# A change to a kernel

A Trainium2 kernel in raw Bass. Each change is traced through the code before it is run; then its result is given, and at the end why.

## The inputs

The reference program's inputs, by name, type and shape:

~~~text
x: float32 [6250, 128]
src: int32 [100000]
dst: int32 [100000]
edge_attr_32: float32 [100000, 32]
edge_weight: float32 [100000]
L0_gnn_W1: float32 [128, 128]
L0_gnn_b1: float32 [128]
L0_gnn_W2: float32 [128, 1]
L0_gnn_b2: float32 [1]
L0_gnn_W4: float32 [128, 128]
L0_gnn_b4: float32 [128]
L1_gnn_W0: float32 [128, 128]
L1_gnn_b0: float32 [128]
L1_gnn_W1: float32 [128, 128]
L1_gnn_b1: float32 [128]
L1_gnn_attention: float32 [2, 4, 32]
L1_gnn_scale: float32 [2, 4, 32]
L1_gnn_offset: float32 [2, 4, 32]
L2_gnn_Wq: float32 [128, 128]
L2_gnn_bq: float32 [128]
L2_gnn_Wk: float32 [128, 128]
L2_gnn_bk: float32 [128]
L2_gnn_Wv: float32 [128, 128]
L2_gnn_bv: float32 [128]
L2_gnn_We: float32 [32, 8]
L2_gnn_be: float32 [8]
L2_gnn_Wo: float32 [128, 128]
L2_gnn_bo: float32 [128]
L2_gnn_ln1_g: float32 [128]
L2_gnn_ln1_b: float32 [128]
L2_gnn_W1: float32 [128, 512]
L2_gnn_b1: float32 [512]
L2_gnn_W2: float32 [512, 128]
L2_gnn_b2: float32 [128]
L2_gnn_ln2_g: float32 [128]
L2_gnn_ln2_b: float32 [128]
L3_gnn_W1: float32 [128, 128]
L3_gnn_a_src1: float32 [4, 32]
L3_gnn_a_dst1: float32 [4, 32]
L3_gnn_b1: float32 [128]
L3_gnn_W2: float32 [128, 128]
L3_gnn_a_src2: float32 [4, 32]
L3_gnn_a_dst2: float32 [4, 32]
L3_gnn_b2: float32 [128]
~~~

## The kernel

This version passes the check below. Parts that the changes do not touch are left out, as marked.

~~~python
import concourse.bass as bass
from concourse import mybir
from contextlib import ExitStack
F32 = mybir.dt.float32
I32 = mybir.dt.int32
BF16 = mybir.dt.bfloat16
ALU = mybir.AluOpType
ACT = mybir.ActivationFunctionType
AX = mybir.AxisListType
N = 6250
E = 100000
D = 128
P = 128
CH = 784
EP = P * CH
B = 14
NG = CH // B
IT = NG // 2
NB = 49
NP = NB * P
KB = 7
KG = NB // KB
LASTV = E - (P - 1) * CH
ROWS = N - (NB - 1) * P
BIG = 1e30
BQ = EP // P
HEADS = [1, 4, 8, 4, 4]
HD1 = [129, 33, 17, 33, 33]
FW = [h * d for h, d in zip(HEADS, HD1)]
GW = [257, 136, 264, 136, 136]
VO = [128, 0, 128, 0, 0]
SW = [129, 136, 144, 136, 136]
ZW = [128, 0, 128, 4, 4]
GMAX, SMAX = max(GW), max(SW)
BIAS = ["L0_gnn_b1", "L0_gnn_W2", "L0_gnn_b4", "L1_gnn_b0", "L1_gnn_b1", "att", "scale0", "scale1",
        "offset0", "offset1", "L2_gnn_bq", "L2_gnn_bk", "L2_gnn_bv", "L2_gnn_bo", "L2_gnn_ln1_g",
        "L2_gnn_ln1_b", "L2_gnn_b2", "L2_gnn_ln2_g", "L2_gnn_ln2_b", "L3_gnn_b1", "L3_gnn_b2",
        "L3_gnn_a_src1", "L3_gnn_a_dst1", "L3_gnn_a_src2", "L3_gnn_a_dst2"]
class Steps:
    def __init__(self, sem, start=0):
        self.sem, self.base, self.k, self.it, self.per = sem, start, 0, None, 0
    def loop(self, it, per):
        self.it, self.per, self.k = it, per, 0
    def close(self, turns):
        assert self.k == self.per, (str(self.sem), self.k, self.per)
        self.base += turns * self.per
        self.it, self.k = None, 0
    def add(self, by=1):
        if self.it is None:
            self.base += by
        else:
            self.k += by
    def value(self):
        return self.base if self.it is None else self.it * self.per + (self.base + self.k)
def build(nc, a, out):
    with ExitStack() as ctx:
        def sb(name, shape, dt=F32):
            return ctx.enter_context(nc.sbuf_tensor(name, shape, dt))
        def sem(name):
            return ctx.enter_context(nc.semaphore(name))
        def dram(name, shape, dt=F32):
            return nc.dram_tensor(name, shape, dt, kind="Internal").ap()
# ... lines 63 to 76 left out
        rows = sb("rows", [P, 2 * B * GMAX])
        dstf = sb("dstf", [P, 2, B, D])
        sums = sb("sums", [P, 2 * B * SMAX])
        msg = sb("msg", [P, B * max(FW)])
        ebuf = sb("ebuf", [P, 8 * CH])
        X = sb("X", [P, NB, D])
# ... lines 83 to 93 left out
        bias = sb("bias", [P, len(BIAS), D])
# ... lines 95 to 98 left out
        WA = [sb(f"WA{p}", [P, 256 if p < 3 else 136]) for p in range(5)]
# ... lines 100 to 111 left out
        cg = sb("cg", [P, 2, B])
# ... lines 113 to 116 left out
        df = sb("df", [P, 8 * (B + 1)])
        ex = sb("ex", [P, 8 * (B + 1)])
        wt = sb("wt", [P, 2, B])
# ... lines 120 to 125 left out
        fixr = sb("fixr", [P, SMAX])
# ... lines 127 to 173 left out
        LB = CH // 7
        lowT = aflat[0:LB, o + 2 * CH:o + 2 * CH + 7 * P].rearrange("r (b c) -> r b c", b=7)
        ntile = B * P
        def hot(at, w):
            half = B * w // 2
            return rows[:, at:at + half].bitcast(BF16).rearrange("p (b w) -> p b w", b=B)
        def hot_turned(at, w):
            half = B * w // 2
            return rows[:, at:at + half].bitcast(BF16).rearrange("p (w b) -> p w b", b=B)
        hotL = [hot_turned(s * ntile // 2, P) for s in range(2)]
        same = [hot(ntile + s * ntile // 2, P) for s in range(2)]
        hotH = [hot_turned(2 * ntile + s * (B * NB // 2), NB) for s in range(2)]
        hotT = [sums[:, s * ntile:(s + 1) * ntile].rearrange("p (b w) -> p b w", b=B) for s in range(2)]
        cell = msg[:, 0:(B + 1) * NB].rearrange("p (b w) -> p b w", w=NB)
        picked = msg[:, (B + 1) * NB:(2 * B + 1) * NB].rearrange("p (b w) -> p b w", w=NB)
        sorted3 = rows[:, 0:CH * 3].rearrange("p (c k) -> p c k", k=3)
        chunkf = ebuf[:, 7 * CH + 4 * P:7 * CH + 4 * P + 8]
        psT = ctx.enter_context(nc.psum_tensor("psT", [P, 1024], F32))
        psM = ctx.enter_context(nc.psum_tensor("psM", [P, 4, 512], F32))
        psX = ctx.enter_context(nc.psum_tensor("psX", [P, 1024], F32))
        psMf = psM[:, :, :].rearrange("p a b -> p (a b)")
        mm256 = psMf[:, 0:KB * 256].rearrange("p (b d) -> p b d", d=256)
        mmX = psX[:, 0:KB * D].rearrange("p (b d) -> p b d", d=D)
        loaded = sem("loaded")
        attr_ready = sem("attr_ready")
        zeroed = sem("zeroed")
        slim_zeroed = sem("slim_zeroed")
        zero_tile = sem("zero_tile")
        pool_const = sem("pool_const")
        consts = sem("consts")
        dst_saved = sem("dst_saved")
        sampled = sem("sampled")
        samples_in = sem("samples_in")
# ... lines 207 to 240 left out
        msg_ready = sem("msg_ready")
        hold_step = sem("hold_step")
        acc_step = sem("acc_step")
# ... lines 244 to 263 left out
        dst_used = sem("dst_used")
        attr_landed = [sem(f"attr_landed{s}") for s in range(2)]
        attr_turned = sem("attr_turned")
        attr_copied = sem("attr_copied")
        ebias_done = sem("ebias_done")
        ebias_kept = sem("ebias_kept")
        scores_ready = sem("scores_ready")
        weights_ready = sem("weights_ready")
# ... lines 272 to 308 left out
        outp = sem("outp")
        def bb(name):
            return BIAS.index(name)
        def grp(it):
            return bass.ds(it * KB, KB)
        LOADS = 8 + len(BIAS) + 3 + 12 + 4
        block = ctx.enter_context(nc.Block())
        XS = [1, 1, 1, 3, 1, 0]
        ZW6 = ZW + [0]
        NAC = [0, 2, 2, 3, 1, 2]
        KD = [3, 23, 19, 32, 14, 16]
        MSG_PARTS = [1, 5, 9, 13]
        KE = [8, 18, 20, 18, 18]
        @block.sync
        def _(sp):
            n = [0]
            def load(dst_ap, src_ap):
                sp.dma_start(dst_ap, src_ap).then_inc(loaded, 16)
                n[0] += 1
            for q, by in ((search_used, 1), (nrow_used, 1), (group_over, 1), (n_stage, 1), (tab_saved, 16), (dtab_saved, 16),
                          (rows_used, 2), (sums_saved[0], 16), (sums_saved[1], 16),
                          (dst_used, 1), (attr_turned, 2), (attr_copied, 1), (ebias_done, 1), (ebias_kept, 1),
                          (hist_used, 2), (built, 2), (place_used, 2)):
                sp.sem_inc(q, by)
            sp.wait_ge(zero_tile, 5)
            load(dsti[0:P - 1, :], a["dst"][0:(P - 1) * CH].rearrange("(p c) -> p c", c=CH))
            load(dsti[P - 1:P, 0:LASTV], a["dst"][(P - 1) * CH:E].rearrange("(p c) -> p c", p=1))
            load(X[:, 0:NB - 1, :], a["x"][0:(NB - 1) * P, :].rearrange("(b p) d -> p b d", p=P))
            load(X[0:ROWS, NB - 1, :], a["x"][(NB - 1) * P:N, :])
            load(src[0:P - 1, 0:CH], a["src"][0:(P - 1) * CH].rearrange("(p c) -> p c", c=CH))
            load(src[P - 1:P, 0:LASTV], a["src"][(P - 1) * CH:E].rearrange("(p c) -> p c", p=1))
            load(ew[0:P - 1, :], a["edge_weight"][0:(P - 1) * CH].rearrange("(p c) -> p c", c=CH))
            load(ew[P - 1:P, 0:LASTV], a["edge_weight"][(P - 1) * CH:E].rearrange("(p c) -> p c", p=1))
            for k, name in enumerate(BIAS):
# ... lines 343 to 392 left out
            for s in range(2):
                sp.wait_ge(sort_out[s], 16 * B * IT)
            sp.dma_start(rows[:, 0:CH * 3], by_src.rearrange("(p c) k -> p (c k)", c=CH)).then_inc(sorted_in, 16)
            sp.wait_ge(ends1_copied, 1)
            sp.dma_start(ends_src.rearrange("(b p) o -> b (p o)", p=P), endT).then_inc(ends1_saved, 16)
            tab = Steps(n_stage, 1)
            for ph in range(6):
                if ph < 5:
                    with sp.Fori(0, KG) as it:
# ... lines 402 to 404 left out
                        sp.dma_start(table[ph].rearrange("(b p) w -> p b w", p=P)[:, grp(it), :],
                                     stage[:, 0:KB * GW[ph]].rearrange("p (b w) -> p b w", b=KB)).then_inc(tab_saved, 16)
                        if ZW[ph]:
                            sp.dma_start(dst_table[ph].rearrange("(b p) w -> p b w", p=P)[:, grp(it), :],
                                         zst[:, 0:KB * ZW[ph]].rearrange("p (b w) -> p b w", b=KB)).then_inc(dtab_saved, 16)
                    tab.close(KG)
                else:
# ... lines 412 to 425 left out
                if ZW[ph]:
# ... lines 427 to 429 left out
                    sp.wait_ge(scattered, 16 * NB * done)
                    sp.dma_start(view[:, 0, :], zrow[:, 0:ZW[ph]]).then_inc(zfirst_out, 16)
                    sp.wait_ge(zfirst_out, 16 * done)
                    if ZW[ph] == 4:
                        sp.wait_ge(tab_saved, 16 + 16 * KG * (ph + 1))
                        sp.wait_ge(dtab_saved, 16 + 16 * KG * done)
                        sp.dma_start(rows[:, 0:CH * 4], view.rearrange("p c d -> p (c d)")).then_inc(slim_in, 16)
                if ZW[ph] == D:
                    q = 1 + [0, 2].index(ph) * NG
                    with sp.Fori(0, IT) as it:
                        for s in range(2):
                            g = it * 2 + s
                            sp.wait_ge(dst_used, g + q)
                            sp.dma_start(dstf[:, s, :, :].rearrange("p b d -> p (b d)"),
                                         view[:, bass.ds(g * B, B), :].rearrange("p b d -> p (b d)")).then_inc(dst_landed[s], 16)
                if ph == 1:
                    sp.wait_ge(attr_ready, 32)
                    with sp.Fori(0, IT) as it:
                        for s in range(2):
                            g = it * 2 + s
                            sp.wait_ge(attr_turned, g + 1)
                            at = bass.ds(g * (B * 32), B * 32)
                            sp.dma_start(attr[0:P - 1, s, :], a["edge_attr_32"][0:(P - 1) * CH, :].rearrange("(p c) d -> p (c d)", c=CH)[:, at]).then_inc(attr_landed[s], 16)
                            sp.dma_start(attr[P - 1:P, s, :], attr_tail.rearrange("(p c) d -> p (c d)", p=1)[:, at]).then_inc(attr_landed[s], 16)
        @block.gpsimd
        def _(pool):
# ... lines 456 to 479 left out
            def scatter_turn(it, first=False):
                for s in range(2):
                    g = it * 2 + s
                    pool.wait_ge(place_ready, g + 1)
                    pool.sem_inc(pool_turn, 1)
                    for j in range(B):
                        pool.indirect_dma_start(by_src[:, :], bass.IndirectOffsetOnAxis(ap=place[:, s, j:j + 1], axis=0),
                                                payload[:, s, j, :], None).then_inc(sort_out[s], 16)
                    if s or not first:
                        pool.wait_ge(sort_out[1 - s], (it + s) * (16 * B))
                        pool.sem_inc(place_used, 1)
# ... lines 491 to 507 left out
            def gather_sums(p):
                nix.add()
                pool.wait_ge(last_staged, nix.value())
                pool.sem_inc(pool_turn, 1)
                pool.wait_ge(nrow_used, used.value())
                pool.sem_inc(pool_turn, 1)
                for b in range(KB):
                    pool.indirect_dma_start(nrow[:, b * SW[p]:(b + 1) * SW[p]], None, states[p][:, :],
                                            bass.IndirectOffsetOnAxis(ap=last_idx[:, b:b + 1], axis=0)).then_inc(nrow_in, 16)
                used.add()
# ... lines 518 to 591 left out
        def _(pe):
            def turn(blocks, src_of):
                for b in range(blocks):
                    last = pe.transpose(psT[:, b * P:(b + 1) * P], src_of(b), ident[:, :])
                return last
# ... lines 597 to 621 left out
            def prefixes(s):
                for i in range(B):
                    for k in range(2):
                        lo = max(i, 7 * k)
                        if lo < 7 * k + 7:
                            m = pe.matmul(psM[:, k, (lo - 7 * k) * NB:7 * NB].rearrange("p (c w) -> p c w", w=NB), hotL[s][:, :, i],
                                          hotH[s][:, :, i].unsqueeze(1).to_broadcast([P, 7 * k + 7 - lo, NB]),
                                          start=(i == 0), stop=(i == 7 * k + 6))
                m.then_inc(prefix_done, 1)
            def rank_turn(it, last=False):
                for s in range(2):
                    g = it * 2 + s
                    pe.wait_ge(cell_ready, g + 1)
                    for j in range(B):
                        t = psX[:, j // 7 * 512 + j % 7 * NB:j // 7 * 512 + (j % 7 + 1) * NB]
                        pe.matmul(t, hotT[s][:, j, :], cell[:, j, :], start=True, stop=False)
                        m = pe.matmul(t, same[s][:, j, :], hotH[s][:, :, j], start=False, stop=True)
                    m.then_inc(ranks_done, 1)
                    if not (last and s):
                        pe.wait_ge(built, g + 4)
                        prefixes(1 - s)
# ... lines 643 to 662 left out
            for ph in range(5):
# ... lines 664 to 714 left out
                if ph == 1:
                    with pe.Fori(0, IT) as it:
                        for s in range(2):
# ... lines 718 to 720 left out
                            for q in range(4):
                                w = P if q < 3 else 64
                                m = pe.transpose(psT[0:w, q * P:(q + 1) * P], attr[:, s, q * P:q * P + w], ident[:, :])
                            m.then_inc(attr_turned, 1)
                            pe.wait_ge(attr_copied, g + 2)
                            pe.wait_ge(ebias_kept, g + 1)
                            for q in range(4):
                                w = P if q < 3 else 64
                                m = pe.matmul(psX[:, q * 32:q * 32 + w // 4], attrT[0:w, q * P:(q + 1) * P], Web[0:w, 0:w // 4],
                                              start=True, stop=True)
                            m.then_inc(ebias_done, 1)
                H, F, d1 = HEADS[ph], FW[ph], HD1[ph]
                last = sums[:, (B + B - 1) * SW[ph]:2 * B * SW[ph]]
                pe.wait_ge(sums_ready, NG * (ph + 1))
                if ph == 0:
                    pe.matmul(psX[:, 0:F], chains[0][:, :], last[:, 0:F], start=True, stop=True).then_inc(st_carry, 1)
                    continue
                pe.wait_ge(st_diag, ph)
# ... lines 739 to 751 left out
        def _(act):
            step = Steps(act_step)
            act.wait_ge(lowT_done, 1)
            act.activation(lowT[:, 0:4, :].rearrange("r b c -> r (b c)"), psT[0:LB, 0:512], ACT.Copy)
            act.activation(lowT[:, 4:7, :].rearrange("r b c -> r (b c)"), psT[0:LB, 512:7 * P], ACT.Copy).then_inc(lowT_copied, 1)
            used = Steps(search_used, 1)
            act.wait_ge(coarse_done, 1)
            with act.Fori(0, KG) as it:
                used.loop(it, 1)
                act.wait_ge(search_used, used.value())
                act.sem_inc(act_step, 1)
                act.activation(last_idx[:, :], crsi[:, grp(it)], ACT.Copy).then_inc(search_idx, 1)
                used.add()
            used.close(KG)
            act.wait_ge(endsT_ready, 1)
            act.activation(endT, psT[0:NB, 0:P], ACT.Copy).then_inc(ends_copied, 1)
            act.wait_ge(index_ready, 1)
            act.wait_ge(ends1_T, 1)
            act.activation(endT, psT[0:NB, 0:P], ACT.Copy).then_inc(ends1_copied, 1)
            act.wait_ge(order_ready, 1)
            t = Steps(n_t)
            aq = Steps(n_act)
            ff = Steps(n_ff)
            for ph in range(6):
                def turned():
                    t.add()
                    act.wait_ge(n_t, t.value())
                    act.activation(xT[:, 0:512], psT[:, 0:512], ACT.Copy)
                    act.activation(xT[:, 512:KB * P], psT[:, 512:KB * P], ACT.Copy).then_inc(n_xT, 1)
                def call(o_ap, i_ap, f, **kw):
                    aq.add()
                    act.wait_ge(n_act, aq.value())
                    act.activation(o_ap, i_ap, f, **kw).then_inc(n_actd, 1)
                def root(k, n, e):
                    call(small[:, k, 0:n], small[:, k, 0:n], ACT.Sqrt, scale=n / (KB * D), bias=eps[:, e:e + 1])
                def sums_index(g):
                    act.activation(last_idx[:, :], nidx[:, 2 if ph == 2 else 0, grp(g)], ACT.Copy).then_inc(last_staged, 1)
                def features(g):
                    if ph:
# ... lines 791 to 798 left out
                    if ph == 3:
# ... lines 800 to 802 left out
                        for half in range(2):
                            for c in range(2):
                                for q in range(2):
                                    ff.add()
                                    act.wait_ge(n_ff, ff.value())
                                    act.activation(hT[:, half * 2 + c, q * 448:(q + 1) * 448], psM[:, c * 2 + q, 0:448], ACT.Gelu,
                                                   scale=1.0, bias=b1c[:, half * 2 + c:half * 2 + c + 1]).then_inc(n_gelu, 1)
                        root(1, KB, 0)
                        root(1, KB, 0)
# ... lines 812 to 818 left out
                    if ph in (1, 2, 3):
                        act.activation(X[:, grp(g), :], t1[:, :, 0:D], ACT.Copy).then_inc(n_kept, 1)
                def tables(g, ahead=False):
                    if ph == 1:
                        root(1, 28, 1)
                    if ph in (0, 2, 4) or ph == 3 and ahead:
                        act.wait_ge(group_over, g + (1 + KG * [0, 2, 3, 4].index(ph)))
                        act.sem_inc(act_step, 1)
                        act.activation(first_idx[:, :], nidx[:, 1, grp(g)], ACT.Copy).then_inc(first_staged, 1)
                if ph:
                    sums_index(0)
# ... lines 830 to 843 left out
                H, d1, F, W = HEADS[ph], HD1[ph], FW[ph], SW[ph]
                act.wait_ge(rows_used, 2 + ph * NG)
                source = src1 if ph == 1 else src
                for s in range(2):
                    act.activation(idx[:, s, :], source[:, s * B:(s + 1) * B], ACT.Copy).then_inc(idx_staged, 1)
                with act.Fori(0, IT) as it:
                    for s in range(2):
                        g = it * 2 + s
                        if ph == 1:
                            act.wait_ge(attr_turned, g + 3)
                            act.sem_inc(act_step, 1)
                            act.activation(attrT[:, 0:3 * P], psT[:, 0:3 * P], ACT.Copy)
                            act.activation(attrT[0:64, 3 * P:4 * P], psT[0:64, 3 * P:4 * P], ACT.Copy).then_inc(attr_copied, 1)
                        act.wait_ge(scores_ready, g + (1 + ph * NG))
                        if ph == 0:
                            act.activation(ex[:, s * B:(s + 1) * B], ex[:, s * B:(s + 1) * B], ACT.Exp, scale=-1.0, bias=b2b[:, 0:1]).then_inc(gate_ready, 1)
                            act.wait_ge(weights_ready, g + 1)
                            act.sem_inc(act_step, 1)
                            for j in range(B):
                                at = (s * B + j) * GW[0] + D
                                m = act.activation(msg[:, j * F:(j + 1) * F], rows[:, at:at + F], ACT.Copy, scale=wt[:, s, j:j + 1])
                                if j in MSG_PARTS[:-1]:
                                    m.then_inc(msg_ready, 1)
                            m.then_inc(rows_used, 1)
                        else:
                            n = H * (B + 1)
                            act.activation(ex[:, 0:n], df[:, 0:n], ACT.Exp).then_inc(weights_ready, 1)
                        act.wait_ge(rows_used, g + (3 + ph * NG))
                        act.sem_inc(act_step, 1)
                        act.activation(idx[:, s, :], source[:, bass.ds((g + 2) * B, B)], ACT.Copy).then_inc(idx_staged, 1)
                        act.wait_ge(sums_ready, g + (1 + ph * NG))
                        act.dma_start(states[ph][0:EP, :].rearrange("(p c) w -> p c w", c=CH)[:, bass.ds(g * B, B), :].rearrange("p b w -> p (b w)"),
                                      sums[:, s * B * W:(s + 1) * B * W]).then_inc(sums_saved[s], 16)
                if ph == 0:
                    continue
                act.wait_ge(st_diff, ph)
                act.activation(dflat[:, 1024:1024 + H * P], dflat[:, 1024:1024 + H * P], ACT.Exp).then_inc(st_exp, 1)
                act.wait_ge(st_turn, ph)
                for k in range(H // 4):
                    m = act.activation(dflat[:, 2048 + k * 512:2048 + (k + 1) * 512], psM[:, 2 + k, :], ACT.Copy)
                m.then_inc(st_copy, 1)
                act.wait_ge(fix_pair, ph)
                act.activation(fixm[:, 2:4, 0:H], fixm[:, 0:2, 0:H], ACT.Exp).then_inc(fix_exp, 1)
        @block.vector
        def _(dve):
            st = Steps(dve_step)
            def link(ins):
                ins.then_inc(dve_step, 1)
                st.add()
                dve.wait_ge(dve_step, st.value())
            def note(ins):
                ins.then_inc(dve_step, 1)
                st.add()
            def tell(ins, steps):
                ins.then_inc(steps.sem, 1)
                steps.add()
                dve.wait_ge(steps.sem, steps.value())
            def tt(o_, a_, b_, op):
                return dve.tensor_tensor(o_, a_, b_, op)
            def ts(o_, a_, s1, op0, s2=None, op1=None):
                if op1 is None:
                    return dve.tensor_scalar(o_, a_, s1, None, op0)
                return dve.tensor_scalar(o_, a_, s1, s2, op0, op1)
            def cp(o_, a_):
                return dve.tensor_scalar(o_, a_, 1.0, None, ALU.mult)
            def stt(o_, a_, s_, b_, op0, op1):
                return dve.scalar_tensor_tensor(o_, a_, s_, b_, op0, op1)
            def red(o_, a_, op=ALU.add):
                return dve.tensor_reduce(o_, a_, AX.X, op)
# ... lines 913 to 930 left out
            link(ts(tA, ident[:, :], dstF[:, 0:1], ALU.mult))
            dve.tensor_scalar(tB, ident[:, :], dstF[:, CH - 1:CH], None, ALU.mult).then_inc(diag_ready, 1)
            link(dve.tensor_copy(chunkf[:, 0:1], fixi[:, 0:1]))
            link(dve.tensor_copy(fixi[:, 0:1], dstF[:, 0:1]))
            dve.tensor_scalar(fixi[:, 1:2], dstF[:, 0:1], 1.0, None, ALU.add).then_inc(first_ready, 1)
            link(dve.memset(cont[:, 0:1], 0.0))
            link(tt(cont[:, 1:CH], dstF[:, 1:CH], dstF[:, 0:CH - 1], ALU.is_equal))
            link(dve.tensor_copy(colf[:, :], coli))
            def chain_masks(k, first, last):
                link(stt(chains[k][:, :], psX[:, 0:P], last, tmpm, ALU.is_equal, ALU.mult))
                link(stt(fars[k][:, :], psX[:, P:2 * P], first, tmp2, ALU.is_equal, ALU.mult))
                link(ts(fars[k][:, :], fars[k][:, :], -1.0, ALU.add, BIG, ALU.mult))
# ... lines 943 to 964 left out
            GS = NG // KG
            use = Steps(search_used, 1)
            with dve.Fori(0, KG) as it:
                use.loop(it, 1)
                st.loop(it, KB - 1)
                for k in range(GS):
# ... lines 971 to 973 left out
                    tt(hotL[s], lowb[:, ce].unsqueeze(1).to_broadcast([P, P, B]), numbers, ALU.is_equal)
                    tt(hotH[s], highb[:, ce].unsqueeze(1).to_broadcast([P, NB, B]), numbers[:, 0:NB, :], ALU.is_equal).then_inc(hist_ready, 1)
                dve.wait_ge(search_rows, it * (16 * KB) + 16 * KB)
                for b in range(KB):
# ... lines 978 to 985 left out
            dve.wait_ge(hist_done, 1)
            dve.tensor_copy(cnt, psM[:, 0, 0:NB]).then_inc(base_asked, 1)
            dve.wait_ge(base_asked, 1)
            dve.wait_ge(base_sums, 1)
            link(dve.tensor_tensor_scan(incl, ones[:, 0:NB], psX[:, 64:64 + NB], 0.0, ALU.mult, ALU.add))
            link(tt(incl, incl, psX[:, 64:64 + NB], ALU.subtract))
            dve.tensor_tensor(base, incl, psX[:, 0:NB], ALU.add).then_inc(base_ready, 1)
            dve.wait_ge(base_ready, 1)
            def build(g, it1, s):
                ce = bass.ds(g * B, B)
                link(cp(lowg[:, :], lowf[:, ce]))
                tt(hotL[s], lowb[:, ce].unsqueeze(1).to_broadcast([P, P, B]), numbers, ALU.is_equal)
                tt(hotH[s], highb[:, ce].unsqueeze(1).to_broadcast([P, NB, B]), numbers[:, 0:NB, :], ALU.is_equal)
                dve.wait_ge(low_landed[s], it1 * 16 + 16)
                ts(hotT[s], dstf[:, s, :, :], nodef[:, 0:1], ALU.is_equal)
                for j in range(B):
                    m = stt(same[s][:, j, :], dstf[:, s, j, :], lowg[:, j:j + 1], tmpm, ALU.is_equal, ALU.mult)
                m.then_inc(built, 1)
                dve.wait_ge(built, g + 3)
            def place_turn(it, last=False):
                for s in range(2):
# ... lines 1007 to 1025 left out
                    link(red(spot[:, :], picked))
                    cp(place[:, s, :], spot[:, :]).then_inc(place_ready, 1)
                    dve.wait_ge(place_ready, g + 1)
            dve.wait_ge(hist_used, 2 * IT + 2)
# ... lines 1030 to 1050 left out
            link(tt(chunkf[:, 1:2], fixr[:, 0:1], chunkf[:, 0:1], ALU.min))
            dve.tensor_scalar(fixi[:, 1:2], chunkf[:, 1:2], -1.0, None, ALU.add).then_inc(index_ready, 1)
            dve.wait_ge(index_ready, 1)
            dve.wait_ge(sorted_in, 16)
# ... lines 1055 to 1064 left out
            link(ts(tA, ident[:, :], cslast[:, 0:1], ALU.mult))
            dve.tensor_scalar(tB, ident[:, :], cslast[:, 1:2], None, ALU.mult).then_inc(diag1_ready, 1)
            dve.tensor_tensor(endf, base, cnt, ALU.add).then_inc(ends1_ready, 1)
            dve.wait_ge(ends1_ready, 1)
# ... lines 1069 to 1074 left out
            link(tt(chunkf[:, 1:2], fixr[:, 0:1], chunkf[:, 0:1], ALU.min))
            dve.tensor_scalar(fixi[:, 2:3], chunkf[:, 1:2], -1.0, None, ALU.add).then_inc(order_ready, 1)
            dve.wait_ge(order_ready, 1)
            dve.wait_ge(zeroed, 16 * NG)
            dve.wait_ge(attr_ready, 32)
            aq = Steps(n_act)
# ... lines 1081 to 1091 left out
            def bcol(name):
                return bias[:, bb(name), :].unsqueeze(1).to_broadcast([P, KB, D])
            def h4(ap, h):
                return ap.rearrange("p b (h d) -> p b h d", h=h)
            def sm(k, h):
                return small[:, k, 0:KB * h].rearrange("p (b h) -> p b h", h=h)
            def ask(ins):
                ins.then_inc(n_act, 1)
                aq.add()
                ad.add()
                dve.wait_ge(n_actd, ad.value())
            def norm(t, tmp, h, o_, last=None):
                n = D // h
                full = [P, KB, h, n]
# ... lines 1106 to 1108 left out
                link(tt(h4(tmp, h), h4(t, h), h4(t, h), ALU.mult))
                ask(red(sm(1, h), h4(tmp, h)))
                link(dve.reciprocal(sm(1, h), sm(1, h)))
                m = tt(h4(o_, h), h4(t, h), sm(1, h).unsqueeze(3).to_broadcast(full), ALU.mult)
                if last is None:
                    link(m)
                else:
                    tell(m, last)
            nscat = 0
            for ph in range(6):
                if ph < 5:
                    st4 = stage[:, 0:KB * GW[ph]].rearrange("p (b w) -> p b w", b=KB)
                    if ph == 0:
                        link(dve.memset(st4[:, :, 256:257], 1.0))
                    elif ph == 2:
                        link(dve.memset(h4(st4[:, :, D:GW[2]], 8)[:, :, :, 16:17], 1.0))
                    else:
                        link(dve.memset(h4(st4[:, :, 0:132], 4)[:, :, :, 32:33], 1.0))
                if ph > 0:
                    R = nrow[:, 0:KB * SW[ph - 1]].rearrange("p (b w) -> p b w", b=KB)
                    H, d1, F = HEADS[ph - 1], HD1[ph - 1], FW[ph - 1]
                def features(g, first=False, between=None):
                    Xg = X[:, grp(g), :]
                    Ag = aux[:, grp(g), 0:D]
                    if not first and ph < 5:
                        dve.wait_ge(n_t, tn.value())
                    if ph in (1, 2, 3) and not first or ph in (2, 3, 4) and first:
                        dve.wait_ge(n_kept, kp.value())
                    kp.add(int(ph in (1, 2, 3)))
# ... lines 1138 to 1213 left out
                    def spread_free():
                        dve.wait_ge(dtab_saved, g * 16 + (16 + 16 * KG * nscat))
                        dve.wait_ge(group_over, g + (1 + KG * nscat))
# ... lines 1217 to 1269 left out
                n = H * (B + 1)
                def hb(ap):
                    return ap[:, 0:n].rearrange("p (h b) -> p h b", h=H)
                if ZW[ph] == 4:
                    dve.wait_ge(slim_in, 16 * (ph - 2))
                    z = rows[:, 0:CH * 4].rearrange("p (c h) -> p c h", h=4)
                    for h in range(4):
                        m = dve.tensor_tensor_scan(ebuf[:, h * CH:(h + 1) * CH], cont[:, :], z[:, :, h], 0.0, ALU.mult, ALU.add)
                        if h < 3:
                            link(m)
                    m.then_inc(slim_done, 1)
                    dve.wait_ge(slim_done, ph - 2)
                e3 = ebuf[:, :].rearrange("p (h c) -> p h c", c=CH)
                for s in range(2):
                    dve.wait_ge(sums_saved[s], 16 + 16 * IT * ph)
                link(dve.memset(sums[:, (2 * B - 1) * W:2 * B * W], 0.0))
                link(dve.memset(dstf[:, 1, B - 1, :], 0.0)) if ZW[ph] == D else None
                link(dve.memset(mx[:, :], 0.0))
                kept = Steps(ebias_kept, 1)
                du = Steps(dst_used, 1 + NG * [0, 0, 1, 0, 0][ph])
                su = Steps(sums_ready, NG * ph)
                ru = Steps(rows_used, 2 + NG * ph)
                sr = Steps(scores_ready, NG * ph)
                holds = Steps(hold_step, (B - 1) * NG * [0, 0, 1, 0, 0][ph])
                accs = Steps(acc_step, (B - 1) * NG * ph)
                parts = Steps(msg_ready)
                wide = int(ZW[ph] == D)
                def expect(g, s, between=None):
                    copied = cp(cg[:, s, :], (cont1 if ph == 1 else cont)[:, bass.ds(g * B, B)])
                    if between:
                        note(copied)
                        between()
                    else:
                        link(copied)
                    if ph:
                        link(ts(hb(nf)[:, :, 1:B + 1], cg[:, s, :].unsqueeze(1).to_broadcast([P, H, B]), -1.0, ALU.add, BIG, ALU.mult))
                def hold(s, j):
                    prev = dstf[:, s, j - 1, :] if j else dstf[:, 1 - s, B - 1, :]
                    if j:
                        dve.wait_ge(hold_step, holds.value())
                    m = stt(dstf[:, s, j, :], prev, cg[:, s, j:j + 1], dstf[:, s, j, :], ALU.mult, ALU.add)
                    if j < B - 1:
                        m.then_inc(hold_step, 1)
                        holds.add()
                    else:
                        m.then_inc(dst_used, 1)
                        du.add()
                def turn(it, last):
                    for s in range(2):
                        g = it * 2 + s
                        ahead = not (last and s)
                        G3 = rows[:, s * B * GW[ph]:(s + 1) * B * GW[ph]].rearrange("p (b w) -> p b w", b=B)
                        S3 = sums[:, s * B * W:(s + 1) * B * W].rearrange("p (b w) -> p b w", b=B)
                        Sp = sums[:, ((2 - s) * B - 1) * W:(2 - s) * B * W]
                        ce = bass.ds(g * B, B)
                        if ph == 1:
                            dve.wait_ge(ebias_done, g + 2)
                            tell(tt(e3[:, :, ce], psX[:, 0:8 * B].rearrange("p (b h) -> p h b", h=8),
                                    beb[:, :].unsqueeze(2).to_broadcast([P, 8, B]), ALU.add), kept)
                        dve.wait_ge(rows_landed[s], it * (16 * B) + (16 * B + ph * IT * 16 * B))
                        if ph == 0:
                            G1 = G3[:, :, 0:D]
                            link(tt(G1, dstf[:, s, :, :], G1, ALU.subtract))
                            link(stt(G1, G1, 0.0, bias[:, bb("L0_gnn_W2"), :].unsqueeze(1).to_broadcast([P, B, D]), ALU.max, ALU.mult))
                            tell(red(ex[:, s * B:(s + 1) * B], G1), sr)
                            if ahead:
                                expect(g + 1, 1 - s)
                            dve.wait_ge(gate_ready, g + 1)
                            link(ts(wt[:, s, :], ex[:, s * B:(s + 1) * B], 1.0, ALU.add))
                            tell(dve.reciprocal(wt[:, s, :], wt[:, s, :]), wr)
                            dve.wait_ge(sums_saved[s], it * 16 + 16)
                        else:
                            note(cp(hb(sc)[:, :, 0], hb(mx)[:, :, B]))
                            s3 = hb(sc)[:, :, 1:B + 1]
                            if ph == 1:
                                link(cp(s3, G3[:, :, 132:136].rearrange("p b h -> p h b")))
                            if ph == 2:
                                link(tt(G3[:, :, 0:D], G3[:, :, 0:D], dstf[:, s, :, :], ALU.mult))
                                link(red(s3.rearrange("p h b -> p b h"), h4(G3[:, :, 0:D], 8)))
                                link(stt(s3, s3, 0.25, e3[:, :, ce], ALU.mult, ALU.add))
                            if ph >= 3:
                                link(tt(s3, G3[:, :, 132:136].rearrange("p b h -> p h b"), e3[:, 0:4, ce], ALU.add))
                                link(stt(s3, s3, 0.2, s3, ALU.mult, ALU.max))
                            link(dve.tensor_tensor_scan(fm[:, 0:n], nf[:, 0:n], sc[:, 0:n], 0.0, ALU.add, ALU.max))
                            link(dve.tensor_tensor_scan(mx[:, 0:n][:, ::-1], nf[:, 1:n + 1][:, ::-1], fm[:, 0:n][:, ::-1], 0.0, ALU.add, ALU.max))
                            tell(tt(df[:, 0:n], sc[:, 0:n], mx[:, 0:n], ALU.subtract), sr)
                            def keep_max():
                                dve.wait_ge(sums_saved[s], it * 16 + (16 + 16 * IT * ph))
                                link(cp(S3[:, :, F:F + H].rearrange("p b h -> p h b"), hb(mx)[:, :, 1:B + 1]))
                            if ahead:
                                expect(g + 1, 1 - s, between=keep_max)
                            else:
                                keep_max()
                            dve.wait_ge(weights_ready, g + (1 + NG * ph))
                            e3x = hb(ex)[:, :, 1:B + 1]
                            if ph == 1:
                                link(tt(e3x, e3x, ew[:, ce].unsqueeze(1).to_broadcast([P, H, B]), ALU.mult))
                            note(tt(fixr[:, 0:F].rearrange("p (h d) -> p h d", h=H), Sp[:, 0:F].rearrange("p (h d) -> p h d", h=H),
                                    hb(ex)[:, :, 0].unsqueeze(2).to_broadcast([P, H, d1]), ALU.mult))
                            tell(tt(msg[:, 0:B * F].rearrange("p (b h d) -> p b h d", b=B, h=H), h4(G3[:, :, V:V + F], H),
                                    e3x.rearrange("p h b -> p b h").unsqueeze(3).to_broadcast([P, B, H, d1]), ALU.mult), ru)
                            dve.wait_ge(dve_step, st.value())
                        if wide and ahead:
                            nxt = (it + s) * 16 + (16 + 16 * IT * [0, 0, 1][ph])
                            dve.wait_ge(dst_landed[1 - s], nxt)
                        for j in range(B):
                            if ph == 0 and j in [0] + [k + 1 for k in MSG_PARTS[:-1]]:
                                if j <= MSG_PARTS[-2]:
                                    parts.add()
                                    dve.wait_ge(msg_ready, parts.value())
                                else:
                                    dve.wait_ge(rows_used, g + 3)
                            if j:
                                dve.wait_ge(acc_step, accs.value())
                                prev = S3[:, j - 1, 0:F]
                            else:
                                prev = fixr[:, 0:F] if ph else Sp[:, 0:F]
                            m = stt(S3[:, j, 0:F], prev, cg[:, s, j:j + 1], msg[:, j * F:(j + 1) * F], ALU.mult, ALU.add)
                            if j < B - 1:
                                m.then_inc(acc_step, 1)
                                accs.add()
                            else:
                                m.then_inc(sums_ready, 1)
                                su.add()
                            if wide and ahead:
                                hold(1 - s, j)
                        dve.wait_ge(sums_ready, su.value())
                        if wide and ahead:
                            dve.wait_ge(dst_used, du.value())
                wr = Steps(weights_ready)
                expect(0, 0)
                if wide:
                    dve.wait_ge(dst_landed[0], 16 + 16 * IT * [0, 0, 1][ph])
                    for j in range(B):
                        hold(0, j)
                    dve.wait_ge(dst_used, du.value())
                counts = ((st, KE[ph]), (kept, 2 * int(ph == 1)), (du, 2 * wide), (su, 2), (ru, 2 * int(ph > 0)), (sr, 2),
                          (wr, 2 * int(ph == 0)), (holds, 2 * (B - 1) * wide), (accs, 2 * (B - 1)), (parts, 6 * int(ph == 0)))
# ... lines 1408 to 1415 left out
                if ph == 0:
                    dve.wait_ge(st_carry, 1)
                    dve.wait_ge(fix_in, 16)
                    dve.tensor_tensor(fixr[:, 0:F], fixr[:, 0:F], psX[:, 0:F], ALU.add).then_inc(fix_ready, 1)
                    dve.wait_ge(fix_ready, 1)
                    continue
# ... lines 1422 to 1428 left out
                link(red(fixk[:, 0:H], vv, ALU.max))
                dve.tensor_tensor(vv, vv, fixk[:, 0:H].unsqueeze(2).to_broadcast(three), ALU.subtract).then_inc(st_diff, 1)
                dve.wait_ge(fix_in, 16 * (ph + 1))
                link(tt(fixk[:, 8:8 + H], fixk[:, 0:H], fixr[:, F:F + H], ALU.max))
                link(tt(fixm[:, 0, 0:H], fixr[:, F:F + H], fixk[:, 8:8 + H], ALU.subtract))
                dve.tensor_tensor(fixm[:, 1, 0:H], fixk[:, 0:H], fixk[:, 8:8 + H], ALU.subtract).then_inc(fix_pair, 1)
                dve.wait_ge(fix_exp, ph)
                dve.wait_ge(st_carry, ph + 1)
                def hd(ap):
                    return ap.rearrange("p (h d) -> p h d", h=H)
                link(tt(hd(msg[:, 0:F]), hd(psX[:, 0:F]), fixm[:, 3, 0:H].unsqueeze(2).to_broadcast([P, H, d1]), ALU.mult))
                link(tt(hd(fixr[:, 0:F]), hd(fixr[:, 0:F]), fixm[:, 2, 0:H].unsqueeze(2).to_broadcast([P, H, d1]), ALU.mult))
                link(tt(fixr[:, 0:F], fixr[:, 0:F], msg[:, 0:F], ALU.add))
                dve.tensor_copy(fixr[:, F:F + H], fixk[:, 8:8 + H]).then_inc(fix_ready, 1)
                dve.wait_ge(fix_ready, ph + 1)
_IN = ["x", "src", "dst", "edge_attr_32", "edge_weight", "L0_gnn_W1", "L0_gnn_b1", "L0_gnn_W2", "L0_gnn_b2",
# ... lines 1445 to 1449 left out
def kernel(**inputs):
# ... lines 1451 to 1460 left out
    attention, scale, offset = (_np.asarray(inputs["L1_gnn_" + n]) for n in ("attention", "scale", "offset"))
# ... lines 1462 to 1467 left out
    for n, v in named.items():
        v = _np.ascontiguousarray(v)
        arrays[f"in_{n}"] = v
        args[n] = nc.dram_tensor(f"in_{n}", v.shape, _mybir.dt.from_np(v.dtype), kind="ExternalInput").ap()
    out = nc.dram_tensor("out_x", (6250, 128), _mybir.dt.float32, kind="ExternalOutput").ap()
# ... lines 1473 to 1475 left out
~~~

## The check

Each version is built for the chip and then run in the instruction-level simulator with its race detector on. The run must end, and the outputs must be finite and agree with the reference within bounds. A version can fail by a data race, a semaphore race, a deadlock, NaN or inf, wrong values, a read of memory that it has not written, or a refusal by the build. The simulator fills memory that was never written with NaN and refuses most reads of bytes that still belong to an earlier tile.

## Change 1, to the kernel above

~~~diff
--- before.py
+++ after.py
@@ -27,7 +27,7 @@
 HEADS = [1, 4, 8, 4, 4]
 HD1 = [129, 33, 17, 33, 33]
 FW = [h * d for h, d in zip(HEADS, HD1)]
-GW = [257, 136, 264, 136, 136]
+GW = [256, 136, 264, 136, 136]
 VO = [128, 0, 128, 0, 0]
 SW = [129, 136, 144, 136, 136]
 ZW = [128, 0, 128, 4, 4]
@@ -188,10 +188,16 @@
         picked = msg[:, (B + 1) * NB:(2 * B + 1) * NB].rearrange("p (b w) -> p b w", w=NB)
         sorted3 = rows[:, 0:CH * 3].rearrange("p (c k) -> p c k", k=3)
         chunkf = ebuf[:, 7 * CH + 4 * P:7 * CH + 4 * P + 8]
-        psT = ctx.enter_context(nc.psum_tensor("psT", [P, 1024], F32))
-        psM = ctx.enter_context(nc.psum_tensor("psM", [P, 4, 512], F32))
-        psX = ctx.enter_context(nc.psum_tensor("psX", [P, 1024], F32))
-        psMf = psM[:, :, :].rearrange("p a b -> p (a b)")
+        psA = ctx.enter_context(nc.psum_tensor("psA", [P, 4096], F32))
+        psMf = psA[:, 0:2048]
+        psM = psMf.rearrange("p (a b) -> p a b", b=512)
+        psT = psA[:, 2048:3072]
+        psX = psA[:, 3072:4096]
+        msgp = psA[:, 0:B * max(FW)]
+        gated = psA[:, 2 * D:(B + 2) * D]
+        exq = psA[:, B * max(FW):B * max(FW) + 8 * (B + 1)]
+        held = psA[:, 2048:2048 + B * D].rearrange("p (b d) -> p b d", d=D)
+        w2p = psA[:, 2048 + B * D:2048 + B * D + D]
         mm256 = psMf[:, 0:KB * 256].rearrange("p (b d) -> p b d", d=256)
         mmX = psX[:, 0:KB * D].rearrange("p (b d) -> p b d", d=D)
         loaded = sem("loaded")
@@ -318,7 +324,7 @@
         NAC = [0, 2, 2, 3, 1, 2]
         KD = [3, 23, 19, 32, 14, 16]
         MSG_PARTS = [1, 5, 9, 13]
-        KE = [8, 18, 20, 18, 18]
+        KE = [10, 18, 20, 18, 18]
         @block.sync
         def _(sp):
             n = [0]
@@ -327,7 +333,7 @@
                 n[0] += 1
             for q, by in ((search_used, 1), (nrow_used, 1), (group_over, 1), (n_stage, 1), (tab_saved, 16), (dtab_saved, 16),
                           (rows_used, 2), (sums_saved[0], 16), (sums_saved[1], 16),
-                          (dst_used, 1), (attr_turned, 2), (attr_copied, 1), (ebias_done, 1), (ebias_kept, 1),
+                          (dst_used, 2), (attr_turned, 2), (attr_copied, 1), (ebias_done, 1), (ebias_kept, 1),
                           (hist_used, 2), (built, 2), (place_used, 2)):
                 sp.sem_inc(q, by)
             sp.wait_ge(zero_tile, 5)
@@ -861,13 +867,13 @@
                             act.sem_inc(act_step, 1)
                             for j in range(B):
                                 at = (s * B + j) * GW[0] + D
-                                m = act.activation(msg[:, j * F:(j + 1) * F], rows[:, at:at + F], ACT.Copy, scale=wt[:, s, j:j + 1])
+                                m = act.activation(gated[:, j * D:(j + 1) * D], rows[:, at:at + D], ACT.Copy, scale=wt[:, s, j:j + 1])
                                 if j in MSG_PARTS[:-1]:
                                     m.then_inc(msg_ready, 1)
                             m.then_inc(rows_used, 1)
                         else:
                             n = H * (B + 1)
-                            act.activation(ex[:, 0:n], df[:, 0:n], ACT.Exp).then_inc(weights_ready, 1)
+                            act.activation(exq[:, 0:n], df[:, 0:n], ACT.Exp).then_inc(weights_ready, 1)
                         act.wait_ge(rows_used, g + (3 + ph * NG))
                         act.sem_inc(act_step, 1)
                         act.activation(idx[:, s, :], source[:, bass.ds((g + 2) * B, B)], ACT.Copy).then_inc(idx_staged, 1)
@@ -1118,11 +1124,9 @@
             for ph in range(6):
                 if ph < 5:
                     st4 = stage[:, 0:KB * GW[ph]].rearrange("p (b w) -> p b w", b=KB)
-                    if ph == 0:
-                        link(dve.memset(st4[:, :, 256:257], 1.0))
-                    elif ph == 2:
+                    if ph == 2:
                         link(dve.memset(h4(st4[:, :, D:GW[2]], 8)[:, :, :, 16:17], 1.0))
-                    else:
+                    elif ph:
                         link(dve.memset(h4(st4[:, :, 0:132], 4)[:, :, :, 32:33], 1.0))
                 if ph > 0:
                     R = nrow[:, 0:KB * SW[ph - 1]].rearrange("p (b w) -> p b w", b=KB)
@@ -1283,10 +1287,11 @@
                 for s in range(2):
                     dve.wait_ge(sums_saved[s], 16 + 16 * IT * ph)
                 link(dve.memset(sums[:, (2 * B - 1) * W:2 * B * W], 0.0))
-                link(dve.memset(dstf[:, 1, B - 1, :], 0.0)) if ZW[ph] == D else None
+                link(dve.memset(held[:, B - 1, :], 0.0)) if ZW[ph] == D else None
+                link(cp(w2p, bias[:, bb("L0_gnn_W2"), :])) if ph == 0 else None
                 link(dve.memset(mx[:, :], 0.0))
                 kept = Steps(ebias_kept, 1)
-                du = Steps(dst_used, 1 + NG * [0, 0, 1, 0, 0][ph])
+                du = Steps(dst_used, 2 + NG * [0, 0, 1, 0, 0][ph])
                 su = Steps(sums_ready, NG * ph)
                 ru = Steps(rows_used, 2 + NG * ph)
                 sr = Steps(scores_ready, NG * ph)
@@ -1294,6 +1299,7 @@
                 accs = Steps(acc_step, (B - 1) * NG * ph)
                 parts = Steps(msg_ready)
                 wide = int(ZW[ph] == D)
+                part, A = (msgp, F) if ph else (gated, D)
                 def expect(g, s, between=None):
                     copied = cp(cg[:, s, :], (cont1 if ph == 1 else cont)[:, bass.ds(g * B, B)])
                     if between:
@@ -1304,10 +1310,10 @@
                     if ph:
                         link(ts(hb(nf)[:, :, 1:B + 1], cg[:, s, :].unsqueeze(1).to_broadcast([P, H, B]), -1.0, ALU.add, BIG, ALU.mult))
                 def hold(s, j):
-                    prev = dstf[:, s, j - 1, :] if j else dstf[:, 1 - s, B - 1, :]
+                    prev = held[:, j - 1, :] if j else held[:, B - 1, :]
                     if j:
                         dve.wait_ge(hold_step, holds.value())
-                    m = stt(dstf[:, s, j, :], prev, cg[:, s, j:j + 1], dstf[:, s, j, :], ALU.mult, ALU.add)
+                    m = stt(held[:, j, :], prev, cg[:, s, j:j + 1], dstf[:, s, j, :], ALU.mult, ALU.add)
                     if j < B - 1:
                         m.then_inc(hold_step, 1)
                         holds.add()
@@ -1329,8 +1335,8 @@
                         dve.wait_ge(rows_landed[s], it * (16 * B) + (16 * B + ph * IT * 16 * B))
                         if ph == 0:
                             G1 = G3[:, :, 0:D]
-                            link(tt(G1, dstf[:, s, :, :], G1, ALU.subtract))
-                            link(stt(G1, G1, 0.0, bias[:, bb("L0_gnn_W2"), :].unsqueeze(1).to_broadcast([P, B, D]), ALU.max, ALU.mult))
+                            link(tt(G1, held, G1, ALU.subtract))
+                            link(stt(G1, G1, 0.0, w2p.unsqueeze(1).to_broadcast([P, B, D]), ALU.max, ALU.mult))
                             tell(red(ex[:, s * B:(s + 1) * B], G1), sr)
                             if ahead:
                                 expect(g + 1, 1 - s)
@@ -1338,13 +1344,14 @@
                             link(ts(wt[:, s, :], ex[:, s * B:(s + 1) * B], 1.0, ALU.add))
                             tell(dve.reciprocal(wt[:, s, :], wt[:, s, :]), wr)
                             dve.wait_ge(sums_saved[s], it * 16 + 16)
+                            note(dve.tensor_tensor_scan(S3[:, :, D], cg[:, s, :], wt[:, s, :], Sp[:, D:D + 1], ALU.mult, ALU.add))
                         else:
                             note(cp(hb(sc)[:, :, 0], hb(mx)[:, :, B]))
                             s3 = hb(sc)[:, :, 1:B + 1]
                             if ph == 1:
                                 link(cp(s3, G3[:, :, 132:136].rearrange("p b h -> p h b")))
                             if ph == 2:
-                                link(tt(G3[:, :, 0:D], G3[:, :, 0:D], dstf[:, s, :, :], ALU.mult))
+                                link(tt(G3[:, :, 0:D], G3[:, :, 0:D], held, ALU.mult))
                                 link(red(s3.rearrange("p h b -> p b h"), h4(G3[:, :, 0:D], 8)))
                                 link(stt(s3, s3, 0.25, e3[:, :, ce], ALU.mult, ALU.add))
                             if ph >= 3:
@@ -1361,12 +1368,12 @@
                             else:
                                 keep_max()
                             dve.wait_ge(weights_ready, g + (1 + NG * ph))
-                            e3x = hb(ex)[:, :, 1:B + 1]
+                            e3x = hb(exq)[:, :, 1:B + 1]
                             if ph == 1:
                                 link(tt(e3x, e3x, ew[:, ce].unsqueeze(1).to_broadcast([P, H, B]), ALU.mult))
                             note(tt(fixr[:, 0:F].rearrange("p (h d) -> p h d", h=H), Sp[:, 0:F].rearrange("p (h d) -> p h d", h=H),
-                                    hb(ex)[:, :, 0].unsqueeze(2).to_broadcast([P, H, d1]), ALU.mult))
-                            tell(tt(msg[:, 0:B * F].rearrange("p (b h d) -> p b h d", b=B, h=H), h4(G3[:, :, V:V + F], H),
+                                    hb(exq)[:, :, 0].unsqueeze(2).to_broadcast([P, H, d1]), ALU.mult))
+                            tell(tt(msgp[:, 0:B * F].rearrange("p (b h d) -> p b h d", b=B, h=H), h4(G3[:, :, V:V + F], H),
                                     e3x.rearrange("p h b -> p b h").unsqueeze(3).to_broadcast([P, B, H, d1]), ALU.mult), ru)
                             dve.wait_ge(dve_step, st.value())
                         if wide and ahead:
@@ -1381,10 +1388,10 @@
                                     dve.wait_ge(rows_used, g + 3)
                             if j:
                                 dve.wait_ge(acc_step, accs.value())
-                                prev = S3[:, j - 1, 0:F]
+                                prev = S3[:, j - 1, 0:A]
                             else:
-                                prev = fixr[:, 0:F] if ph else Sp[:, 0:F]
-                            m = stt(S3[:, j, 0:F], prev, cg[:, s, j:j + 1], msg[:, j * F:(j + 1) * F], ALU.mult, ALU.add)
+                                prev = fixr[:, 0:A] if ph else Sp[:, 0:A]
+                            m = stt(S3[:, j, 0:A], prev, cg[:, s, j:j + 1], part[:, j * A:(j + 1) * A], ALU.mult, ALU.add)
                             if j < B - 1:
                                 m.then_inc(acc_step, 1)
                                 accs.add()
~~~

### Trace

**Step 1. The diff, hunk by hunk.**
- `GW[0]` goes from 257 to 256: row width of table 0, `stage`, `rows` and `at`.
- `psT`, `psM` and `psX` become views of one `psA` of 4096 fp32. New views are `msgp`, `gated`, `exq`, `held` and `w2p`.
- `KE[0]` goes from 8 to 10.
- The starting value of `dst_used` goes from 1 to 2.
- ACT writes `gated` (D wide) in phase 0 and `exq` in later phases.
- The memset of stage column 256 goes.
- The phase prologue clears `held[:, B - 1, :]`, fills `w2p`, and starts `du` at 2.
- `part, A` selects the message view and its width.
- `hold` writes `held` from `dstf`.
- Score reads use `held`, `w2p` and `exq`.
- A scan writes column D of `S3` in phase 0.
- Accumulation runs over `0:A`.

**Step 2. The PSUM map.** A bank is 512 fp32. `psMf` is 0:2048 (banks 0-3), `psT` 2048:3072 (banks 4-5) and `psX` 3072:4096 (banks 6-7), so matmul outputs keep the bank offsets they had. `max(FW)` is 136, so `msgp` is 0:1904 and `exq` is 1904:2024. `gated` is 256:2048. `held` is 2048:3840 and `w2p` is 3840:3968. The total is 16 KiB, what the three tensors took. `held` spans all of `psT` and part of `psX`, so lifetimes have to carry it.

**Step 3. Operand rules.** The Trainium skill's PSUM page says a VectorE instruction may take one tensor input from PSUM, and that a second reads as zeros.
- `hold` takes `prev` from PSUM and `dstf` from SBUF.
- `tt(G1, held, G1)` and the `w2p` stt have one PSUM input each.
- `tt(e3x, e3x, ew...)` has one.
- The `fixr` product reads `Sp` and `exq`: one.
- The `msgp` product reads `G3` and `e3x`: one.
- Accumulation reads `prev` from SBUF and `part` from PSUM.

All PSUM writes are fp32 from DVE or ACT; no Pool instruction or DMA touches the new views. `dstf` still receives the DMA in SBUF. The rule is kept everywhere.

**Step 4. Phase 0: do ACT's writes of `gated` meet DVE's reads in a bank?** Previously `msg` was SBUF, so overlap was harmless. Now banks matter.
- j=0,1 occupy 256:512, bank 0.
- j=2..5 occupy 512:1024, bank 1.
- j=6..9 are bank 2, and j=10..13 bank 3.

ACT increments `msg_ready` at j=1, 5 and 9. DVE waits at j=0, 2 and 6 with `parts`, and at j=10 with `dve.wait_ge(rows_used, g + 3)`. While DVE reads bank 0, ACT can be in bank 1 or later, never back in bank 0. The offset `2 * D` makes the parts fall on bank edges. For the next turn ACT needs `weights_ready` g+2, which DVE raises only after `dve.wait_ge(sums_ready, su.value())` of the present turn. Interleaved holds write banks 4-7, where ACT has nothing in this phase's edge loop. No collision results.

**Step 5. Phases 1-4: `exq` shares bank 3 with `msgp`.** ACT writes `exq` after `scores_ready`. DVE tells `sr`, then does `expect` and `keep_max`, all in SBUF, then waits `weights_ready`. The previous turn's `msgp` reads ended at its `sums_ready` wait. In phase 2 the read of `held` is linked before `sr`, and holds start after `weights_ready`. In phase 1's edge loop PE uses `psT` and `psX` only, banks 4-7. The two engines alternate on banks 0-3.

**Step 6. Does PE overwrite `held` or `w2p`?** They live only in phases 0 and 2. PE's printed code for an edge loop is under `if ph == 1`; in phases 0 and 2 it goes to `pe.wait_ge(sums_ready, NG * (ph + 1))`. The carry matmul into `psX[:, 0:F]` follows that wait. The last read of `held` is in the last turn, linked before its sums. Stitch writes to `psM` also follow this wait, after the last `msgp` read. At phase entry, the features and tables work on these banks lies partly in left-out lines, so its last reader is not seen. DVE reaches the memset in its own program order after its share of that work.

**Step 7. `held` as one buffer.** `hold(0, ...)` before the loop starts from `held[:, 13, :]`, zeroed and linked. For j=0 it reads row 13 and writes row 0; for j=13 it reads row 12 and overwrites row 13. Each j waits `hold_step`, and the end waits `dst_used`. In turn g the subtraction (or product in phase 2) is linked before hold for g+1 begins, so old contents are consumed first. `w2p` is written and linked before the loop, and its bytes start exactly where `held` ends.

**Step 8. `dst_used` by hand.** SP loads g=0 and g=1 at value 2 (waits 1 and 2). The prologue hold makes 3, and load g=2 into slot 0 waits 3: slot 0 has just been read. Turn 0 holds slot 1, makes 4, and load g=3 waits 4. The last load, g=55, waits 56, reached by hold 53, which last read slot 1. The end value is 2+56=58. In phase 2, g=0 waits 57 and g=1 waits 58; `du` starts at 58. The prologue hold gives 59, which load g=2 waits for. Both counts agree.

Does slot 1's earlier load hit older uses? In phase 0 the removed memset of `dstf[:, 1, B - 1, :]` was the late writer, and it is gone. The sort's uses finish on DVE (`built` waited) before it makes tables, whose scatter SP waits for with `scattered`. Slot 0 already relied on that chain.

**Step 9. The denominator scan.** The old ones column gave `wt` as message column 128. The scan computes `cg[j]*prev + wt[j]` with initial `Sp[:, D:D+1]`, the same recurrence. `Sp` is row 27 for s=0 and row 13 for s=1; row 27 was zeroed across W=129. `wt` was waited through `tell`, `cg` was linked in the preceding turn, and `sums_saved[s]` is waited before the write. The initial value is a [P, 1] pointer scalar, a form the skill's Vector page names for `tensor_tensor_scan`.

Is the scan finished when ACT sends `sums`? It only has `note`, with no wait in that turn. However, VectorE is a strict FIFO, and fourteen accumulations follow, thirteen of them behind an `acc_step` wait, before `sums_ready` rises; the scan precedes them all. The next turn's first `link` waits a count including the scan, so the next scan's `Sp` is complete. PE's read of `last[:, 0:F]`, 129 wide, comes behind `sums_ready` NG.

**Step 10. Counts and widths.** Per turn phase 0 has links tt, stt, `expect`, ts, plus the new note: 5, or 10 per trip, equal to `KE[0]`. The removed memset lay outside a loop, so `KD` is untouched. `parts` remains 6 per trip. `at` is (s*14+j)*256+128 with 128 columns read, inside a row of 256. How `features` and `tables` fill stage 0 is partly left out; column 256 had its own memset.

**Step 11. Weighing.** No printed line yields a fault. The riskiest new access is ACT's write of `gated` beside DVE's reads, closed by `MSG_PARTS` matching the bank edges at 512, 1024 and 1536. Second is `held` over `psT` and `psX`, closed on exit by PE's `sums_ready` wait; its entry rests partly on unseen lines. The forecast is a pass.

Verdict before the run: it passes the check (chance of passing: 83 in 100).

### Result

The version passed the check. It also gave the right result on a Trainium2 chip.

## Why change 1 passed

A near version failed with a data race:

~~~text
PsumBankConflict: PSUM bank conflict (core 0): DVE READ(psA) and the earlier Activation WRITE(psA) both use PSUM bank 0, partitions 0-31, and nothing orders them: the earlier instruction is Activation instruction #39 and engine DVE is only synchronized with Activation instructions through #37.
Prior Instruction I-2587 : ACT Activation out=[dt.float32@psA_set+387:[[4096, 128], [1, 129]]] in=[dt.float32@rows_set+899:[[7392, 128], [1, 129]], 0, dt.float32@wt_set+3:[[28, 128], [1, 1]], 0] func=ActivationFunctionType.Copy 
[cut]
~~~

From that version to this one (the hunks that bear on the fault; 3 others are left out):

~~~diff
--- before.py
+++ after.py
@@ -195,4 +195,5 @@
         psX = psA[:, 3072:4096]
         msgp = psA[:, 0:B * max(FW)]
+        gated = psA[:, 2 * D:(B + 2) * D]
         exq = psA[:, B * max(FW):B * max(FW) + 8 * (B + 1)]
         held = psA[:, 2048:2048 + B * D].rearrange("p (b d) -> p b d", d=D)
@@ -867,5 +868,5 @@
                             for j in range(B):
                                 at = (s * B + j) * GW[0] + D
-                                m = act.activation(msgp[:, j * F:(j + 1) * F], rows[:, at:at + F], ACT.Copy, scale=wt[:, s, j:j + 1])
+                                m = act.activation(gated[:, j * D:(j + 1) * D], rows[:, at:at + D], ACT.Copy, scale=wt[:, s, j:j + 1])
                                 if j in MSG_PARTS[:-1]:
                                     m.then_inc(msg_ready, 1)
@@ -1301,4 +1300,5 @@
                 parts = Steps(msg_ready)
                 wide = int(ZW[ph] == D)
+                part, A = (msgp, F) if ph else (gated, D)
                 def expect(g, s, between=None):
                     copied = cp(cg[:, s, :], (cont1 if ph == 1 else cont)[:, bass.ds(g * B, B)])
@@ -1345,4 +1345,5 @@
                             tell(dve.reciprocal(wt[:, s, :], wt[:, s, :]), wr)
                             dve.wait_ge(sums_saved[s], it * 16 + 16)
+                            note(dve.tensor_tensor_scan(S3[:, :, D], cg[:, s, :], wt[:, s, :], Sp[:, D:D + 1], ALU.mult, ALU.add))
                         else:
                             note(cp(hb(sc)[:, :, 0], hb(mx)[:, :, B]))
@@ -1388,8 +1389,8 @@
                             if j:
                                 dve.wait_ge(acc_step, accs.value())
-                                prev = S3[:, j - 1, 0:F]
+                                prev = S3[:, j - 1, 0:A]
                             else:
-                                prev = fixr[:, 0:F] if ph else Sp[:, 0:F]
-                            m = stt(S3[:, j, 0:F], prev, cg[:, s, j:j + 1], msgp[:, j * F:(j + 1) * F], ALU.mult, ALU.add)
+                                prev = fixr[:, 0:A] if ph else Sp[:, 0:A]
+                            m = stt(S3[:, j, 0:A], prev, cg[:, s, j:j + 1], part[:, j * A:(j + 1) * A], ALU.mult, ALU.add)
                             if j < B - 1:
                                 m.then_inc(acc_step, 1)
~~~

The change could most easily break in phase 0, where ACT writes the weighted messages into PSUM while DVE still accumulates earlier ones. The handshake is coarse: ACT signals at `MSG_PARTS` j=1, 5, 9 and DVE waits at j=0, 2, 6 and 10. So DVE's read of part j=0..1 can run beside ACT's write of j=2, and the two must lie in different banks.

`gated = psA[:, 2 * D:(B + 2) * D]` with D-wide pieces does that: j=0,1 fill 256:512, j=2..5 fill 512:1024, j=6..9 and j=10..13 the next two banks. Each signal falls on a bank edge.

The near version wrote `msgp[:, j * F:(j + 1) * F]` with F=129 from column 0. Its message shows the write at psA+387, which is 3·129, so j=3; its columns 387:516 lie in bank 0 (0:512) but for the last four. DVE was synchronized through Activation #37 and the write is #39, two later, which fits the signal at j=1. DVE's read, likely j=0 or 1, shares bank 0. To make the pieces 128 wide, column 128 moved to the `tensor_tensor_scan` on `S3[:, :, D]`. The PSUM skill page gives the rule: two engines may not be in one bank × quadrant at once, at whatever addresses.

The trace in hindsight. The forecast was right. Step 4 decided it: it listed the bank of every j and matched it with the signals, the very point on which the near version failed. Step 9 covered the scan that makes 128-wide pieces possible.

One phrase is false. Step 7 says "Each j waits `hold_step`"; in `hold` that wait stands under `if j:`, so j=0 does not make it. Row 13, which j=0 reads, is ordered by the linked memset before the prologue and by the `dst_used` wait after each set of holds, so the order that step 7 argues for still holds.

The doubts on phase entry (step 6) and on filling stage 0 (step 10) rested on left-out lines; the simulator pass and the right chip result settle them for the runs made. For the sort's use of slot 1, step 8 leaned partly on the chain that slot 0 already used.

To carry over. When messages passed between ScalarE and VectorE move from SBUF to PSUM with partial signals, check that every signal falls on a bank edge: list each piece's column range against the 512-column fp32 banks, since disjoint columns in one bank still collide.
